# A change to a kernel

A Trainium2 kernel in Tile for eight cores. Each change is traced through the code before it is run; then its result is given, and at the end why.

## The inputs

From the reference program:

~~~python
kernel_name = 'mk_adj_resnorm_d2_adj_256_fabafa'
def setup_float32(seed: int = 0):
    np.random.seed(seed)
    _w = jnp.asarray
    def _rec_inputs():
        import jax
        import jax.numpy as jnp
        _gk = jax.random.key(0)
        x = -0.0002928 + 1 * jax.random.normal(jax.random.fold_in(_gk, 1), (16, 1024, 256), jnp.float32)
        _a = jax.random.bernoulli(jax.random.fold_in(_gk, 2), 0.03125, (1024, 1024))
        _a = jnp.logical_or(_a, jnp.swapaxes(_a, -1, -2))
        _a = jnp.logical_or(_a, jnp.eye(1024, dtype=bool))
        _af = _a.astype(jnp.float32)
        _af = _af * jax.random.uniform(jax.random.fold_in(_gk, 3), (1024, 1024), jnp.float32, 0.05, 5.06092)
        adj = _af
        return x, adj
    x, adj = _rec_inputs()
    def _L0_gnn_setup():
        import jax, jax.numpy as jnp
        import numpy as np
        HEADS = 4
        key = jax.random.key(0)
        k1, k2, k3 = jax.random.split(key, 3)
        B, N, C = (16, 1024, 256)
        x = jax.random.normal(k1, (B, N, C), dtype=jnp.float32)
        para = jnp.ones((1, C, 32, 32), dtype=jnp.float32)
        adj = jax.random.normal(k2, (N, N), dtype=jnp.float32)
        kv_w = jax.random.normal(k3, (C, 2 * C), dtype=jnp.float32) * 0.02
        return {'x': x, 'para': para, 'adj': adj, 'kv_w': kv_w}
    _L0_gnn_all = _L0_gnn_setup()
    _L0_gnn_in = {k: v for k, v in _L0_gnn_all.items() if k in ('para', 'kv_w', )}
    del _L0_gnn_all
    def _L1_gnn_setup():
        import jax, jax.numpy as jnp
        import numpy as np
        EPS = 1e-05
        def _batchnorm(x, gamma, beta):
            mu = jnp.mean(x, axis=0)
            var = jnp.var(x, axis=0)
            return (x - mu) * jax.lax.rsqrt(var + EPS) * gamma + beta
        key = jax.random.key(0)
        ks = jax.random.split(key, 4)
        b, n, d, h, o = (32, 2048, 256, 512, 256)
        features = jax.random.normal(ks[0], (b, n, d), dtype=jnp.float32)
        A = jax.random.uniform(ks[1], (n, n), dtype=jnp.float32)
        lim1 = float(np.sqrt(6.0 / (d + h)))
        W1 = jax.random.uniform(ks[2], (h, d), minval=-lim1, maxval=lim1, dtype=jnp.float32)
        b1 = jnp.zeros((h,), jnp.float32)
        lim2 = float(np.sqrt(6.0 / (h + o)))
        W2 = jax.random.uniform(ks[3], (o, h), minval=-lim2, maxval=lim2, dtype=jnp.float32)
        b2 = jnp.zeros((o,), jnp.float32)
        g1 = jnp.ones((h,), jnp.float32)
        be1 = jnp.zeros((h,), jnp.float32)
        g2 = jnp.ones((o,), jnp.float32)
        be2 = jnp.zeros((o,), jnp.float32)
        return {'features': features, 'A': A, 'W1': W1, 'b1': b1, 'g1': g1, 'be1': be1, 'W2': W2, 'b2': b2, 'g2': g2, 'be2': be2}
    _L1_gnn_all = _L1_gnn_setup()
    _L1_gnn_in = {k: v for k, v in _L1_gnn_all.items() if k in ('W1', 'b1', 'g1', 'be1', 'W2', 'b2', 'g2', 'be2', )}
    del _L1_gnn_all
    return {
        "x": x,
        "adj": adj,
        "L0_gnn_para": _L0_gnn_in["para"],
        "L0_gnn_kv_w": _L0_gnn_in["kv_w"],
        "L1_gnn_W1": _L1_gnn_in["W1"],
        "L1_gnn_b1": _L1_gnn_in["b1"],
        "L1_gnn_g1": _L1_gnn_in["g1"],
        "L1_gnn_be1": _L1_gnn_in["be1"],
        "L1_gnn_W2": _L1_gnn_in["W2"],
        "L1_gnn_b2": _L1_gnn_in["b2"],
        "L1_gnn_g2": _L1_gnn_in["g2"],
        "L1_gnn_be2": _L1_gnn_in["be2"],
    }
def setup_inputs():
    return {k: jnp.asarray(v).astype(jnp.bfloat16) for k, v in setup_float32(0).items()}
~~~

## The kernel

This version passes the check below. Parts that the changes do not touch are left out, as marked.

~~~python
from contextlib import ExitStack
import numpy as np
from concourse import bass, dve_ops, mybir
from concourse.kernels.custom_comms.operand import DstId, remote_transfer
from concourse.libnrt import (
    TRN2_NUM_CORES_PER_NODE,
    PhysicalAddress,
    get_dma_mask_from_physical,
    logical_to_physical_core_id,
)
from concourse.masks import make_identity
NODE = TRN2_NUM_CORES_PER_NODE
BF = mybir.dt.bfloat16
F32 = mybir.dt.float32
ACT = mybir.ActivationFunctionType
ALU = mybir.AluOpType
AX = mybir.AxisListType
B = 2
N = 1024
C = 256
T = 8
H = 4
HD = 64
HID = 512
EPS = 1e-5
FMAX = 3.4028234e38
DEN_LO, DEN_HI = 1e-20, 1e30
SM_SCALE = 1.0 * (1.0 + 1e-6) / (np.sqrt(HD) + 1e-6)
PIECES = (2, 2, 4, 4, 4)
WARM1 = 18
BUDGET, BUDGET1 = 520, 640
FILL = 700
def input_shard_spec():
    return {"x": (("core_a", "core_b", "hbm"), None, None)}
def kernel(tc, ins, outs):
# ... lines 36 to 38 left out
    ET = mybir.EngineType
    with tc.sbuf_pool(name="keep", bufs=1) as keep, ExitStack() as pstack, ExitStack() as astack:
# ... lines 41 to 43 left out
        def misc(shape=(128, 512)):
            return psm.tile(list(shape), F32, name="misc")
        def xtile():
            return psx.tile([128, 2, 512], F32, name="X")
        def otile():
            return pso.tile([128, 2, 512], F32, name="O")
        ident = keep.tile([128, 128], BF, name="ident")
        make_identity(nc, ident[:])
        eps_t = keep.tile([128, 1], F32, name="eps_t")
        nc.vector.memset(eps_t[:], EPS)
        x1 = keep.tile([128, B, T, C], BF, name="x1")
        W1T = keep.tile([128, 2, HID], BF, name="W1T")
        W2T = keep.tile([128, 4, C], BF, name="W2T")
        g1 = keep.tile([128, 4], BF, name="g1")
        be1 = keep.tile([128, 4], BF, name="be1")
        g2 = keep.tile([128, 2], BF, name="g2")
        be2 = keep.tile([128, 2], BF, name="be2")
        hraw = keep.tile([128, 4, B, N], BF, name="hraw")
        st1 = keep.tile([128, 4, 5, 3], F32, name="st1")
        nc.gpsimd.memset(st1[:], float(N))
        with tc.sbuf_pool(name="early", bufs=1) as ep, tc.sbuf_pool(name="work", bufs=2) as wp:
            xs = ep.tile([128, B, T, C], BF, name="xs")
            xT = ep.tile([128, B, 2, N], BF, name="xT")
            adj = ep.tile([128, T, N], BF, name="adj")
            AT = ep.tile([128, T, N], BF, name="AT")
            para = ep.tile([128, 2, N], BF, name="para")
            kvw = ep.tile([128, 2, 2 * C], BF, name="kvw")
            kT = ep.tile([128, B, 2, N], BF, name="kT")
            qT = ep.tile([128, B, 2, N], BF, name="qT")
            va = ep.tile([128, B, T, H, HD + 1], BF, name="va")
            att = ep.tile([128, B, T, C], BF, name="att")
            fs = ep.tile([128, B, T, C], BF, name="fs")
            aggT = ep.tile([128, B, 2, N], BF, name="aggT")
            drow = ep.tile([128, N], F32, name="drow")
            rec = ep.tile([128, B, 4, 2, 2, 2], F32, name="rec")
            nrec = B * 4 * 2 * 2 * 2
            okay = ep.tile([128, nrec], F32, name="okay")
            okn = ep.tile([128, 1], F32, name="okn")
            unsafe = ep.tile([1, 1], mybir.dt.int32, name="unsafe")
            nc.sync.dma_start_transpose(out=xT[:, 0, :, :], in_=x_d[0, :, :])
            nc.scalar.dma_start(out=kvw[:], in_=ins["L0_gnn_kv_w"].rearrange("(k p) o -> p k o", p=128))
            nc.scalar.dma_start(out=xs[:, 0, :, :], in_=x_d[0, :, :].rearrange("(t p) c -> p t c", p=128))
            av = adj_d.rearrange("(t p) m -> p t m", p=128)
            for i in range(4):
                nc.sync.dma_start(out=adj[:, 2 * i : 2 * i + 2, :], in_=av[:, 2 * i : 2 * i + 2, :])
            nc.sync.dma_start_transpose(out=xT[:, 1, :, :], in_=x_d[1, :, :])
            nc.sync.dma_start(
                out=para[:], in_=ins["L0_gnn_para"].rearrange("a (k p) h w -> p (a k) (h w)", p=128)
# ... lines 92 to 103 left out
            invc = ep.tile([128, 128], BF, name="invc")
            nc.vector.memset(invc[:], 1.0 / C)
            onec = ep.tile([128, 1], BF, name="onec")
            nc.vector.memset(onec[:], 1.0)
            warm = fs[:, 0, 0:2, :].rearrange("p t c -> p (t c)")
            nc.gpsimd.memset(warm, 0.0)
            mhalf = ep.tile([128, T], F32, name="mhalf")
            nc.vector.memset(mhalf[:], -0.5)
            ones_f = ep.tile([128, 128], F32, name="ones_f")
            nc.gpsimd.memset(ones_f[:], 1.0)
            nc.gpsimd.memset(va[:, :, :, :, HD : HD + 1], 1.0)
            cn = ep.tile([128, B, T], F32, name="cn")
            ncn = ep.tile([128, B, T], F32, name="ncn")
            nc1 = ep.tile([128, T], F32, name="nc1")
            crow, chalf, W = {}, {}, {}
            def utile(t):
                return hraw[:, t % 4, :, :].rearrange("p b n -> p (b n)").bitcast(F32)
            def mm(out_ap, lhsT, rhs, start, stop):
                nc.tensor.matmul(out_ap, lhsT=lhsT, rhs=rhs, start=start, stop=stop)
            def rowmean(ps_ap, b, hf):
                for k in range(2):
                    mm(ps_ap, invc[:], xT[:, b, k, hf * 512 : (hf + 1) * 512], k == 0, k == 1)
            def colmean(pc, b, neg):
                for t in range(T):
                    for k in range(2):
                        mm(
                            pc[:, t : t + 1], xT[:, b, k, t * 128 : (t + 1) * 128], invc[:, 0:1],
                            t == 0 and k == 0, t == T - 1 and k == 1,
                        )
                nc.vector.tensor_copy(cn[:, b, :], pc[:, 0:T])
                nc.vector.tensor_scalar(out=ncn[:, b, :], in0=pc[:, 0:T], scalar1=neg, scalar2=None, op0=ALU.mult)
            def q_evac(b, ct, n0, n1, ps_ap):
                nc.vector.custom_op(
                    dve_ops.TENSOR_MUL_SAT, out=qT[:, b, ct, n0:n1], in0=ps_ap, in1=para[:, ct, n0:n1], s0=FMAX, s1=0.0
                )
            def kT_mm(ps_ap, b, hp, n0, n1):
                for k in range(2):
                    mm(ps_ap, kvw[:, k, hp * 128 : (hp + 1) * 128], xT[:, b, k, n0:n1], k == 0, k == 1)
            def v_piece(b, t2):
                ps = misc((128, 2, C))
                for i in range(2):
                    for k in range(2):
                        mm(
                            ps[:, i, :], xT[:, b, k, (2 * t2 + i) * 128 : (2 * t2 + i + 1) * 128],
                            kvw[:, k, C : 2 * C], i == 0 and k == 0, i == 1 and k == 1,
                        )
                evac(va[:, b, 2 * t2 : 2 * t2 + 2, :, 0:HD], ps[:].rearrange("p t (h d) -> p t h d", h=H))
                yield 526
            def kT_piece(b, hp, hf):
                ps = misc()
                kT_mm(ps[:], b, hp, hf * 512, hf * 512 + 512)
                evac(kT[:, b, hp, hf * 512 : hf * 512 + 512], ps[:])
                yield 526
            def u0_abs(t):
                u = utile(t)
                nc.scalar.activation(out=u, in_=crow[0][:], func=ACT.Abs, bias=ncn[:, 0, t : t + 1])
                return u, -1.0, 0.0
            def u0_min(t):
                u = utile(t)
                nc.vector.scalar_tensor_tensor(
                    out=u, in0=crow[0][:], scalar=cn[:, 0, t : t + 1], in1=chalf[0][:], op0=ALU.min, op1=ALU.subtract
                )
                return u, 2.0, ncn[:, 0, t : t + 1]
            def w0_sig(u, sc, bias):
                sg = wp.tile([128, N], BF, name="sg", bufs=4)
                nc.scalar.activation(out=sg[:], in_=u, func=ACT.Sigmoid, scale=sc, bias=bias)
                return sg
            def w0_mult(t, sg, eng):
                W[0, t] = wp.tile([128, N], BF, name="W", bufs=9)
                eng.tensor_tensor(out=W[0, t][:], in0=sg[:], in1=adj[:, t, :], op=ALU.mult)
            U1 = {}
            def u1_tile(t, how):
                u = utile(t)
                if how == "pool":
                    nc.gpsimd.tensor_scalar(
                        out=u, in0=crow[1][:], scalar1=cn[:, 1, t : t + 1], scalar2=2.0, op0=ALU.min, op1=ALU.mult
                    )
                    nc.gpsimd.tensor_tensor(out=u, in0=u, in1=crow[1][:], op=ALU.subtract)
                    U1[t] = (u, 0.5, ncn[:, 1, t : t + 1])
                else:
                    nc.scalar.activation(out=u, in_=crow[1][:], func=ACT.Abs, bias=nc1[:, t : t + 1])
                    U1[t] = (u, -0.5, 0.0)
            deg = ep.tile([128, T], F32, name="deg")
            dinv = ep.tile([128, T], F32, name="dinv")
            nd = fs[:, 1, 0:4, :].rearrange("p t (a c) -> p (t a) c", a=2)
            ddm = aggT[:, 1, :, :].rearrange("p d n -> p (d n)").bitcast(F32).rearrange("p (t c) -> p t c", t=T)
            noti = ep.tile([128, 128], BF, name="noti")
            nc.gpsimd.tensor_scalar(out=noti[:], in0=ident[:], scalar1=-1.0, scalar2=1.0, op0=ALU.mult, op1=ALU.add)
            def diag_blocks():
                for t in range(T):
                    blk = AT[:, t, t * 128 : (t + 1) * 128]
                    nc.gpsimd.tensor_tensor(out=nd[:, t, :], in0=blk, in1=noti[:], op=ALU.mult)
                for t in range(T):
                    blk = AT[:, t, t * 128 : (t + 1) * 128]
                    nc.gpsimd.tensor_tensor(out=blk, in0=blk, in1=ident[:], op=ALU.add)
            def degrees():
                pd = misc()
                for t in range(T):
                    for k in range(T):
                        mm(pd[:, t : t + 1], adj[:, k, t * 128 : (t + 1) * 128], onec[:], t == 0 and k == 0, False)
                    for k in range(T):
                        src = nd[:, t, :] if k == t else AT[:, k, t * 128 : (t + 1) * 128]
                        mm(pd[:, t : t + 1], src, onec[:], False, t == T - 1 and k == T - 1)
                    yield 460
                nc.vector.tensor_scalar(out=deg[:], in0=pd[:, 0:T], scalar1=1.0, scalar2=None, op0=ALU.add)
                nc.gpsimd.tensor_tensor(out=dinv[:], in0=deg[:], in1=mhalf[:], op=ALU.pow)
                fill.extend([(0, None)] * 3 + [(1600, dinv_diagonals)])
            def dinv_diagonals():
                for t in range(T):
                    nc.vector.tensor_scalar(
                        out=ddm[:, t, :], in0=ident[:], scalar1=dinv[:, t : t + 1], scalar2=None, op0=ALU.mult
                    )
                dd_done.append(1)
            dd_done = []
            def drow_piece(hf):
                pr = misc()
                for i in range(4):
                    mm(pr[:, i * 128 : (i + 1) * 128], ones_f[:], ddm[:, 4 * hf + i, :], i == 0, i == 3)
                    if i % 2:
                        yield 500
                sl = slice(hf * 512, (hf + 1) * 512)
                nc.vector.tensor_copy(drow[:, sl], pr[:])
            def g1_piece(ct, hf):
                ps = misc()
                sl = slice(hf * 512, (hf + 1) * 512)
                for t in range(T):
                    mm(ps[:], xs[:, 1, t, ct * 128 : (ct + 1) * 128], W[1, t][:, sl], t == 0, t == T - 1)
                    if t % 2 == 1:
                        yield 526
                q_evac(1, ct, hf * 512, hf * 512 + 512, ps[:])
            def agg_mm(ps_ap, b, dt, nh, m0, m1):
                for mt in range(m0, m1):
                    mm(
                        ps_ap, fs[:, b, mt, dt * 128 : (dt + 1) * 128], AT[:, mt, nh * 512 : (nh + 1) * 512],
                        mt == 0, mt == T - 1,
                    )
            def agg_evac(b, dt, nh, ps_ap):
                sl = slice(nh * 512, (nh + 1) * 512)
                nc.vector.tensor_tensor(out=aggT[:, b, dt, sl], in0=ps_ap, in1=drow[:, sl], op=ALU.mult)
            def agg_piece(b, dt, nh):
                ps = misc()
                for m in range(0, T, 2):
                    agg_mm(ps[:], b, dt, nh, m, m + 2)
                    yield 526
                agg_evac(b, dt, nh, ps[:])
            def h_mm(ps_ap, b, ht, nh):
                for k in range(2):
                    mm(ps_ap, W1T[:, k, ht * 128 : (ht + 1) * 128], aggT[:, b, k, nh * 512 : (nh + 1) * 512], k == 0, k == 1)
            def h_piece(b, ht, nh):
                ps = misc()
                h_mm(ps[:], b, ht, nh)
                sl = slice(nh * 512, (nh + 1) * 512)
                evac(hraw[:, ht, b, sl], ps[:])
                yield 526
            hsum = ep.tile([128, 2, 4], F32, name="hsum")
            def h0_sums():
                for ht in range(4):
                    src = hraw[:, ht, 0, :]
                    for i, func in enumerate((ACT.Copy, ACT.Square)):
                        junk = wp.tile([128, N], BF, name="W", bufs=9)
                        nc.scalar.activation(out=junk[:], in_=src, func=func, accum_out=hsum[:, i, ht : ht + 1])
            def h0_stats():
                nc.vector.tensor_scalar(out=st1[:, :, 0, 1], in0=hsum[:, 0, :], scalar1=1.0 / N, scalar2=None, op0=ALU.mult)
                nc.vector.tensor_tensor(out=hsum[:, 0, :], in0=hsum[:, 0, :], in1=st1[:, :, 0, 1], op=ALU.mult)
                nc.vector.tensor_tensor(out=st1[:, :, 0, 2], in0=hsum[:, 1, :], in1=hsum[:, 0, :], op=ALU.subtract)
            def h1_stats(ht, nh, ps):
                nc.vector.bn_stats(st1[:, ht, 1 + 2 * nh : 3 + 2 * nh, :].rearrange("p a k -> p (a k)"), ps)
            def h_last(b, ht, nh):
                ps = bank()
                h_mm(ps[:], b, ht, nh)
                if b == 1:
                    h1_stats(ht, nh, ps[:])
                nc.scalar.copy(out=hraw[:, ht, b, nh * 512 : (nh + 1) * 512], in_=ps[:])
            def ln1_stats(b, nq):
                ts2 = slice(nq * 2, nq * 2 + 2)
                nc.vector.tensor_tensor(out=att[:, b, ts2, :], in0=att[:, b, ts2, :], in1=xs[:, b, ts2, :], op=ALU.add)
                s6 = wp.tile([128, 2, 6], F32, name="s6")
                mv = wp.tile([128, 2, 2], F32, name="mv")
                for i in range(2):
                    nc.vector.bn_stats(s6[:, i, :], att[:, b, nq * 2 + i, :])
                for i in range(2):
                    nc.vector.bn_aggr(mv[:, i, :], s6[:, i, :])
                return mv
            def ln1_apply(b, nq, dst, mv, sc, eng):
                for i in range(2):
                    t = nq * 2 + i
                    eng.tensor_scalar(
                        out=dst[:, b, t, :], in0=att[:, b, t, :], scalar1=mv[:, i, 0:1], scalar2=sc[:, i : i + 1],
                        op0=ALU.subtract, op1=ALU.mult,
                    )
            def ln1(b, nq):
                cell = {}
                def stats():
                    mv = cell["mv"] = ln1_stats(b, nq)
                    ve = wp.tile([128, 2], F32, name="ve")
                    nc.gpsimd.tensor_scalar(out=ve[:], in0=mv[:, :, 1], scalar1=EPS, scalar2=None, op0=ALU.add)
                    rs = cell["rs"] = wp.tile([128, 2], F32, name="rs")
                    nc.gpsimd.tensor_tensor(out=rs[:], in0=ve[:], in1=mhalf[:, 0:2], op=ALU.pow)
                    rd = cell["rd"] = wp.tile([128, 2], F32, name="rd")
                    nc.gpsimd.tensor_tensor(out=rd[:], in0=rs[:], in1=dinv[:, nq * 2 : nq * 2 + 2], op=ALU.mult)
                def apply():
                    ln1_apply(b, nq, fs, cell["mv"], cell["rd"], nc.vector)
                    ln1_apply(b, nq, x1, cell["mv"], cell["rs"], nc.gpsimd)
                return [(1250, stats), (0, None), (0, None), (520, apply)]
            def ln1_last(b, nq):
                mv = ln1_stats(b, nq)
                rs = wp.tile([128, 2], F32, name="rs")
                nc.scalar.activation(out=rs[:], in_=mv[:, :, 1], func=ACT.Sqrt, bias=eps_t[:, 0:1])
                nc.vector.reciprocal(rs[:], rs[:])
                rd = wp.tile([128, 2], F32, name="rd")
                nc.vector.tensor_tensor(out=rd[:], in0=rs[:], in1=dinv[:, nq * 2 : nq * 2 + 2], op=ALU.mult)
                ln1_apply(b, nq, fs, mv, rd, nc.vector)
                ln1_apply(b, nq, x1, mv, rs, nc.gpsimd)
            def check_sums():
                rv = rec[:].rearrange("p b q h j t -> p (b q h j t)")
                nc.vector.tensor_scalar(out=okay[:], in0=rv, scalar1=1.0 / DEN_HI, scalar2=None, op0=ALU.is_ge)
                nc.vector.scalar_tensor_tensor(
                    out=okay[:], in0=rv, scalar=1.0 / DEN_LO, in1=okay[:], op0=ALU.is_le, op1=ALU.mult
                )
                nc.vector.reduce_sum(out=okn[:], in_=okay[:], axis=AX.X)
            def check_total():
                ps = bank()
                mm(ps[0:1, 0:1], ones_f[:, 0:1], okn[:], True, True)
                nc.vector.tensor_scalar(
                    out=unsafe[:], in0=ps[0:1, 0:1], scalar1=-1.0, scalar2=float(128 * nrec), op0=ALU.mult, op1=ALU.add
                )
# ... lines 330 to 343 left out
            def redo_rows(b, t):
                scale = SM_SCALE * (2.0 if b == 0 else 1.0)
                qt = wp.tile([128, 2, 128], BF, name="qt")
                nc.vector.tensor_copy(qt[:], qT[:, b, :, bass.ds(t * 128, 128)])
                for h in range(H):
                    hp, j = h // 2, h % 2
                    pj = slice(j * 64, (j + 1) * 64)
                    mx = wp.tile([128, 2], F32, name="mx")
                    sh = wp.tile([128, 1], F32, name="sh")
                    halves = [bank() for _ in range(2)]
                    P = wp.tile([128, N], BF, name="sg", bufs=4)
# ... lines 355 to 367 left out
                    PT = wp.tile([128, N], BF, name="sg", bufs=4)
# ... lines 369 to 385 left out
                s6 = wp.tile([128, 2, 6], F32, name="s6")
                mv = wp.tile([128, 2, 2], F32, name="mv")
                rs = wp.tile([128, 2], F32, name="rs")
# ... lines 389 to 391 left out
                nc.vector.reciprocal(rs[:, 0:1], rs[:, 0:1])
                nc.vector.tensor_tensor(out=rs[:, 1:2], in0=rs[:, 0:1], in1=dinv[:, bass.ds(t, 1)], op=ALU.mult)
                for dst, i in ((x1, 0), (fs, 1)):
                    nc.vector.tensor_scalar(
                        out=dst[:, b, bass.ds(t, 1), :].rearrange("p a c -> p (a c)"), in0=row, scalar1=mv[:, 0, 0:1],
                        scalar2=rs[:, i : i + 1], op0=ALU.subtract, op1=ALU.mult,
                    )
            groups = [(b, 2 * h2 + i, hp) for b in range(B) for h2 in range(2) for hp in range(2) for i in range(2)]
            units = [g + (mp,) for g in groups for mp in range(4)]
            NU = len(units)
            Xs, Ps, Os = {}, {}, {}
            def S(u):
                b, nq, hp, mp = units[u]
                Xs[u] = xtile()
                for i in range(2):
                    mt = 2 * mp + i
                    for j in range(2):
                        pj = slice(j * 64, (j + 1) * 64)
                        mm(
                            Xs[u][:, j, i * 256 : (i + 1) * 256], kT[pj, b, hp, mt * 128 : (mt + 1) * 128],
                            qT[pj, b, hp, nq * 256 : (nq + 1) * 256], True, True,
                        )
            def EXP(u):
                Ps[u] = wp.tile([128, 2, 512], BF, name="P", bufs=6)
                nc.scalar.activation(
                    out=Ps[u][:], in_=Xs.pop(u)[:], func=ACT.Exp, scale=SM_SCALE * (2.0 if units[u][0] == 0 else 1.0)
                )
            def PV(u):
                b, nq, hp, mp = units[u]
                if (b, nq, hp, mp) == (0, 0, 0, 0) or (b == 1 and mp == 0):
                    Os[0] = otile()
                o, P = Os[0], Ps.pop(u)
                w_ = 4 * (HD + 1)
                r = rec[:, b, nq, hp, :, :]
                to = att[:, b, nq * 2 : nq * 2 + 2, hp * 128 : (hp + 1) * 128].rearrange("p t (j d) -> p j t d", j=2)
                if b == 0:
                    bank_ = (u // 4) % 2
                    for i in range(2):
                        for j in range(2):
                            for nt in range(2):
                                c0_ = (2 * j + nt) * (HD + 1)
                                mm(
                                    o[:, bank_, c0_ : c0_ + HD + 1], P[:, j, i * 256 + nt * 128 : i * 256 + (nt + 1) * 128],
                                    va[:, b, 2 * mp + i, 2 * hp + j, :],
                                    mp == 0 and i == 0 and j == 0 and nt == 0, mp == 3 and i == 1 and j == 1 and nt == 1,
                                )
                    sums = o[:, bank_, 0:w_].rearrange("p (j t d) -> p j t d", j=2, t=2)
                else:
                    for i in range(2):
                        for j in range(2):
                            for nt in range(2):
                                for half in range(2):
                                    pj = slice(half * 64, (half + 1) * 64)
                                    c0_ = (2 * j + nt) * (HD + 1)
                                    mm(
                                        o[:, half, c0_ : c0_ + HD + 1],
                                        P[pj, j, i * 256 + nt * 128 : i * 256 + (nt + 1) * 128],
                                        va[pj, b, 2 * mp + i, 2 * hp + j, :],
                                        mp == 0 and i == 0 and j == 0 and nt == 0,
                                        mp == 3 and i == 1 and j == 1 and nt == 1,
                                    )
                if mp == 3:
                    if b == 1:
                        ob = wp.tile([128, w_], F32, name="ob")
                        nc.vector.tensor_copy(ob[:], o[:, 1, 0:w_])
                        os_ = wp.tile([128, 2, 2, HD + 1], F32, name="os")
                        nc.vector.tensor_tensor(
                            out=os_[:].rearrange("p j t d -> p (j t d)"), in0=o[:, 0, 0:w_], in1=ob[:], op=ALU.add
                        )
                        sums = os_[:]
                    nc.vector.reciprocal(r, sums[:, :, :, HD])
                    nc.vector.tensor_tensor(
                        out=to, in0=sums[:, :, :, 0:HD], in1=r.unsqueeze(3).broadcast_to([128, 2, 2, HD]), op=ALU.mult
                    )
                    if hp == 1 and (b, nq) != (1, 3):
                        fill.extend(ln1(b, nq))
            ABS0, ORDER0 = (0, 3, 6), (0, 2, 1, 3, 5, 4, 6, 7)
            with tc.manual_schedule(engines={ET.PE, ET.Activation, ET.DVE}):
                nc.scalar.activation(out=nc1[:, 0:1], in_=eps_t[:], func=ACT.Sigmoid)
                wps = otile()
                cps = misc()
                for i in range(8):
                    mm(wps[:, 0, :], warm[:, 0:128], warm, i == 0, i == 7)
                colmean(cps, 0, -1.0)
                c0, k0 = xtile(), xtile()
                for hf in range(2):
                    rowmean(c0[:, hf, :], 0, hf)
                crow[0] = wp.tile([128, N], F32, name="crow", bufs=1)
                chalf[0] = wp.tile([128, N], F32, name="chalf", bufs=1)
                nc.scalar.copy(out=crow[0][:], in_=c0[:].rearrange("p h n -> p (h n)"))
                for hf in range(2):
                    kT_mm(k0[:, hf, :], 0, 0, hf * 512, hf * 512 + 512)
                wps = otile()
                for i in range(10):
                    mm(wps[:, 0, :], warm[:, 0:128], warm, i == 0, i == 9)
                u, sg = {}, {}
                u[0] = u0_abs(0)
                nc.vector.tensor_copy(kT[:, 0, 0, :], k0[:].rearrange("p h n -> p (h n)"))
                nc.vector.tensor_scalar(out=chalf[0][:], in0=crow[0][:], scalar1=0.5, scalar2=None, op0=ALU.mult)
                u[1] = u0_min(1)
                sg[0] = w0_sig(*u[0])
# ... lines 493 to 512 left out
                w0_mult(7, sg[7], nc.vector)
                ga = xtile()
                gb = [misc() for _ in range(2)]
                acc = [[ga[:, 0, :], ga[:, 1, :]], [gb[0][:], gb[1][:]]]
                for i, t in enumerate(ORDER0):
                    for ct in range(2):
                        for hf in range(2):
                            mm(
                                acc[ct][hf], xs[:, 0, t, ct * 128 : (ct + 1) * 128],
                                W[0, t][:, hf * 512 : (hf + 1) * 512], i == 0, i == T - 1,
# ... lines 523 to 528 left out
                evac_on_act = False
                def evac(out_ap, ps):
                    def on_act():
                        nc.scalar.copy(out=out_ap, in_=ps)
                    if evac_on_act and not act_jobs:
                        act_jobs.append(on_act)
                    else:
                        nc.vector.tensor_copy(out_ap, ps)
                def flush_act():
                    for j in act_jobs:
                        j()
                    act_jobs.clear()
                fill, act_jobs = [], []
                bg = []
                def mean1():
                    pc = misc()
                    colmean(pc, 1, -0.5)
                    nc.vector.tensor_scalar(out=nc1[:], in0=cn[:, 1, :], scalar1=-1.0, scalar2=None, op0=ALU.mult)
                    yield 400
                    crow[1] = wp.tile([128, N], F32, name="crow", bufs=1)
                    chalf[1] = wp.tile([128, N], F32, name="chalf", bufs=1)
                    for hf in range(2):
                        pc = misc()
                        sl = slice(hf * 512, hf * 512 + 512)
                        for k in range(2):
                            mm(pc[:], invc[:], xT[:, 1, k, sl], k == 0, k == 1)
                        nc.vector.tensor_copy(crow[1][:, sl], pc[:])
                        yield 526
                    nc.vector.tensor_scalar(out=chalf[1][:], in0=crow[1][:], scalar1=0.5, scalar2=None, op0=ALU.mult)
                for t2 in range(4):
                    bg.append((0, 2 * (t2 // 2), v_piece(0, t2)))
                bg.append((0, 4, mean1()))
                for hf in range(2):
                    bg.append((0, 4, kT_piece(0, 1, hf)))
                bg.append((4, 8, degrees()))
                for hf in range(2):
                    bg.append((0, 22, kT_piece(1, 0, hf)))
                for hf in range(2):
                    bg.append((14, 24, drow_piece(hf), lambda: dd_done))
                for t2 in range(4):
                    bg.append((10, 26, v_piece(1, t2)))
                for hf in range(2):
                    bg.append((24, 28 + 16 * hf, g1_piece(0, hf), lambda: len(w1_done) == T))
                    if hf == 0:
                        for h2 in range(2):
                            bg.append((24, 36, kT_piece(1, 1, h2)))
                    bg.append((24, 36 + 16 * hf, g1_piece(1, hf), lambda: len(w1_done) == T))
                for nh in range(2):
                    for dt in range(2):
                        bg.append((38, NU, agg_piece(0, dt, nh)))
                for nh in range(2):
                    for ht in range(4):
                        bg.append((38, NU, h_piece(0, ht, nh)))
                budget = 0.0
                def pull(u, add):
                    nonlocal budget
                    budget = min(budget + add, 1500)
                    while bg and (bg[0][1] <= u or (budget > 0 and bg[0][0] <= u)):
                        if len(bg[0]) > 3 and not bg[0][3]():
                            if bg[0][1] > u:
                                break
                            while not bg[0][3]():
                                f = fill.pop(0)[1]
                                if f:
                                    f()
                        try:
                            budget -= next(bg[0][2])
                        except StopIteration:
                            bg.pop(0)
                fbudget = 0.0
                def refill(add):
                    nonlocal fbudget
                    fbudget = min(fbudget + add, 2000)
                    while fill and fbudget > 0:
                        cost, f = fill.pop(0)
                        if f is None:
                            break
                        f()
                        fbudget -= cost
                def u1_half(t, hf):
                    sl = slice(hf * 512, (hf + 1) * 512)
                    if hf == 0:
                        U1[t] = (utile(t), 1.0, ncn[:, 1, t : t + 1])
                    nc.vector.scalar_tensor_tensor(
                        out=U1[t][0][:, sl], in0=crow[1][:, sl], scalar=cn[:, 1, t : t + 1], in1=chalf[1][:, sl],
                        op0=ALU.min, op1=ALU.subtract,
                    )
                    if hf == 1:
                        u1_done.add(t)
                def tanh1(t):
                    uu, sc, bias = U1[t]
                    TH[t] = wp.tile([128, N], F32, name="th")
                    nc.scalar.activation(out=TH[t][:], in_=uu, func=ACT.Tanh, scale=sc, bias=bias)
                    fill[:0] = [(660, lambda hf=hf: w1_half(t, hf)) for hf in range(2)]
                def w1_half(t, hf):
                    sl = slice(hf * 512, (hf + 1) * 512)
                    if hf == 0:
                        W[1, t] = wp.tile([128, N], BF, name="W", bufs=9)
                    nc.vector.scalar_tensor_tensor(
                        out=W[1, t][:, sl], in0=TH[t][:, sl], scalar=1.0, in1=adj[:, t, sl], op0=ALU.add, op1=ALU.mult
                    )
                    if hf == 1:
                        w1_done.add(t)
                TH, w1_done, u1_done = {}, set(), set()
                how1 = ("dve", "dve", "pool", "dve", "pool", "act", "pool", "dve")
                when1 = {10: 0, 12: 1, 14: 2, 16: 3, 18: 4, 20: 5, 24: 6, 26: 7}
                diag_blocks()
                for u in range(0, NU + 2, 2):
                    if u == NU:
                        break
                    if u in (6, 12, 16):
                        u1_tile({6: 2, 12: 4, 16: 6}[u], "pool")
                    t = when1.get(u + 4)
                    if t is not None and how1[t] == "dve":
                        fill[:0] = [(660, lambda t=t, hf=hf: u1_half(t, hf)) for hf in range(2)]
                    if u < NU:
                        EXP(u)
                    if u in when1:
                        t = when1[u]
                        if how1[t] == "act":
                            u1_tile(t, "act")
                        while not (how1[t] != "dve" or t in u1_done) or len(TH) - len(w1_done) > 1:
                            f = fill.pop(0)[1]
                            if f:
                                f()
# ... lines 654 to 660 left out
                    refill(2 * FILL)
                    pull(u, 2 * BUDGET if u < 28 else 2 * BUDGET1)
                    if u < NU:
                        EXP(u + 1)
# ... lines 665 to 670 left out
                flush_act()
                for _, f in fill:
                    if f:
                        f()
                PV(NU - 1)
                for i, e in enumerate(bg):
                    for _ in e[2]:
                        pass
# ... lines 679 to 684 left out
                astack.close()
                ps8 = pstack.enter_context(tc.psum_pool(name="ps8", bufs=8, reuse_waits="tile"))
                def bank(shape=(128, 512)):
                    return ps8.tile(list(shape), F32, name="bank")
                def keep_warm(n):
                    ps = bank()
                    for i in range(n):
                        mm(ps[:], ident[:], adj[:, 0, 0:512], i == 0, i == n - 1)
# ... lines 693 to 717 left out
        def exchange(st, nt, name):
            trip = keep.tile([128, nt, 3], F32, name=f"trip{name}")
# ... lines 720 to 722 left out
            slots = keep.tile([128, 8, nt, 3], F32, name=f"slots{name}")
# ... lines 724 to 729 left out
            gm = keep.tile([128, nt, 2], F32, name=f"gm{name}")
# ... lines 731 to 733 left out
        def scale_shift(gm, g, be, nt, name):
            sd = keep.tile([128, nt], F32, name=f"sd{name}")
            nc.scalar.activation(out=sd[:], in_=gm[:, :, 1], func=ACT.Sqrt, bias=eps_t[:, 0:1])
            nc.vector.reciprocal(sd[:], sd[:])
            s = keep.tile([128, nt], F32, name=f"s{name}")
            tn = keep.tile([128, nt], F32, name=f"t{name}")
            nc.vector.tensor_tensor(out=s[:], in0=sd[:], in1=g[:], op=ALU.mult)
            nc.vector.tensor_tensor(out=tn[:], in0=gm[:, :, 0], in1=s[:], op=ALU.mult)
            nc.vector.tensor_tensor(out=tn[:], in0=tn[:], in1=be[:], op=ALU.subtract)
            return s, tn
        gm1 = exchange(st1[:], 4, "a")
        s1, tn1 = scale_shift(gm1, g1, be1, 4, "a")
        with tc.sbuf_pool(name="late", bufs=1) as lp, tc.sbuf_pool(name="lw", bufs=4) as lw:
            npc = len(PIECES)
            off = [sum(PIECES[:i]) for i in range(npc)]
            near = [lp.tile([128, 3, PIECES[i], C], BF, name=f"near{i}") for i in range(npc)]
            far = [lp.tile([128, 4, PIECES[i], C], BF, name=f"far{i}") for i in range(npc)]
            hr = lp.tile([128, 4, B, N], BF, name="hr")
            oraw = lp.tile([128, 2, B * N], BF, name="oraw")
            yT = lp.tile([128, 2, B * N], BF, name="yT")
            fin = [lp.tile([128, PIECES[i], C], BF, name=f"fin{i}") for i in range(npc)]
            st2 = lp.tile([128, 2, 4, 6], F32, name="st2")
            hv = hraw[:].rearrange("p h b n -> p h (b n)")
            hrv = hr[:].rearrange("p h b n -> p h (b n)")
            t1 = keep.tile([128, 4], F32, name="t1")
# ... lines 759 to 798 left out
            ) as cc:
                with tc.manual_schedule(engines={ET.PE, ET.Activation, ET.DVE}):
                    def y_part(k0, k1, ot):
                        sl = slice(k0 * 256, k1 * 256)
                        nc.vector.tensor_scalar(
                            out=yT[:, ot, sl], in0=oraw[:, ot, sl], scalar1=s2[:, ot : ot + 1],
                            scalar2=tn2[:, ot : ot + 1], op0=ALU.mult, op1=ALU.subtract,
                        )
                    def y_rows(k):
                        for i in range(2):
                            for ot in range(2):
                                nc.tensor.matmul(
                                    pairs[k][:, i, ot * 128 : (ot + 1) * 128],
                                    lhsT=yT[:, ot, (2 * k + i) * 128 : (2 * k + i + 1) * 128], rhs=ident[:], start=False,
                                    stop=(i == 1 and ot == 1),
                                )
                    def stats(k):
                        s6 = lw.tile([128, 2, 6], F32, name="s6l")
                        mv = lw.tile([128, 2, 2], F32, name="mvl")
                        sd = lw.tile([128, 2], F32, name="sdl")
                        for i in range(2):
                            nc.vector.bn_stats(s6[:, i, :], pairs[k][:, i, :])
                        for i in range(2):
                            nc.vector.bn_aggr(mv[:, i, :], s6[:, i, :])
                        nc.scalar.activation(out=sd[:], in_=mv[:, :, 1], func=ACT.Sqrt, bias=eps_t[:, 0:1])
                        cell[k] = mv, sd
                    def apply(k):
# ... lines 826 to 828 left out
                        nm = lw.tile([128, 2], F32, name="nml")
# ... lines 830 to 875 left out
            def put(i, ranks):
                for r in ranks:
                    src = fin[i][:] if r == 0 else near[i][:, r - 1, :, :] if r < 4 else far[i][:, r - 4, :, :]
                    nc.sync.dma_start(out=ov[:, r, off[i] : off[i] + PIECES[i], :], in_=src)
# ... lines 880 to 890 left out
def recv_total(arm, ranks):
    lg0 = arm.logical % NODE - arm.logical % 8
    dst = logical_to_physical_core_id(lg0, arm.node_id_4, trn_type="TRN2")
    total = 0
    for r in ranks:
        src = logical_to_physical_core_id(lg0 + r, arm.node_id_4, trn_type="TRN2")
        total += bin(get_dma_mask_from_physical(src, dst)).count("1")
    return total
~~~

## The check

Each version is built for the chip and then run in the instruction-level simulator with its race detector on. The run must end, and the outputs must be finite and agree with the reference within bounds. A version can fail by a data race, a semaphore race, a deadlock, NaN or inf, wrong values, a read of memory that it has not written, or a refusal by the build. The simulator fills memory that was never written with NaN and refuses most reads of bytes that still belong to an earlier tile. Tile gives a tile its slot at its first write; tiles of one tag take their slots in the order in which the code first writes them, while other ready work may be reordered; a deadlock over slots is found when the kernel is built.

## Change 1, to the kernel above

~~~diff
--- before.py
+++ after.py
@@ -116,8 +116,11 @@
             ncn = ep.tile([128, B, T], F32, name="ncn")
             nc1 = ep.tile([128, T], F32, name="nc1")
             crow, chalf, W = {}, {}, {}
+            SLOT1 = (0, 1, 2, 0, 1, 3, 0, 1)
             def utile(t):
                 return hraw[:, t % 4, :, :].rearrange("p b n -> p (b n)").bitcast(F32)
+            def utile1(t):
+                return utile(SLOT1[t])
             def mm(out_ap, lhsT, rhs, start, stop):
                 nc.tensor.matmul(out_ap, lhsT=lhsT, rhs=rhs, start=start, stop=stop)
             def rowmean(ps_ap, b, hf):
@@ -141,14 +144,16 @@
                     mm(ps_ap, kvw[:, k, hp * 128 : (hp + 1) * 128], xT[:, b, k, n0:n1], k == 0, k == 1)
             def v_piece(b, t2):
                 ps = misc((128, 2, C))
+                v_mm(b, t2, ps)
+                evac(va[:, b, 2 * t2 : 2 * t2 + 2, :, 0:HD], ps[:].rearrange("p t (h d) -> p t h d", h=H))
+                yield 526
+            def v_mm(b, t2, ps):
                 for i in range(2):
                     for k in range(2):
                         mm(
                             ps[:, i, :], xT[:, b, k, (2 * t2 + i) * 128 : (2 * t2 + i + 1) * 128],
                             kvw[:, k, C : 2 * C], i == 0 and k == 0, i == 1 and k == 1,
                         )
-                evac(va[:, b, 2 * t2 : 2 * t2 + 2, :, 0:HD], ps[:].rearrange("p t (h d) -> p t h d", h=H))
-                yield 526
             def kT_piece(b, hp, hf):
                 ps = misc()
                 kT_mm(ps[:], b, hp, hf * 512, hf * 512 + 512)
@@ -173,7 +178,7 @@
                 eng.tensor_tensor(out=W[0, t][:], in0=sg[:], in1=adj[:, t, :], op=ALU.mult)
             U1 = {}
             def u1_tile(t, how):
-                u = utile(t)
+                u = utile1(t)
                 if how == "pool":
                     nc.gpsimd.tensor_scalar(
                         out=u, in0=crow[1][:], scalar1=cn[:, 1, t : t + 1], scalar2=2.0, op0=ALU.min, op1=ALU.mult
@@ -418,47 +423,33 @@
                 )
             def PV(u):
                 b, nq, hp, mp = units[u]
-                if (b, nq, hp, mp) == (0, 0, 0, 0) or (b == 1 and mp == 0):
+                if mp == 0:
                     Os[0] = otile()
                 o, P = Os[0], Ps.pop(u)
                 w_ = 4 * (HD + 1)
                 r = rec[:, b, nq, hp, :, :]
                 to = att[:, b, nq * 2 : nq * 2 + 2, hp * 128 : (hp + 1) * 128].rearrange("p t (j d) -> p j t d", j=2)
-                if b == 0:
-                    bank_ = (u // 4) % 2
-                    for i in range(2):
-                        for j in range(2):
-                            for nt in range(2):
+                for i in range(2):
+                    for j in range(2):
+                        for nt in range(2):
+                            for half in range(2):
+                                pj = slice(half * 64, (half + 1) * 64)
                                 c0_ = (2 * j + nt) * (HD + 1)
                                 mm(
-                                    o[:, bank_, c0_ : c0_ + HD + 1], P[:, j, i * 256 + nt * 128 : i * 256 + (nt + 1) * 128],
-                                    va[:, b, 2 * mp + i, 2 * hp + j, :],
-                                    mp == 0 and i == 0 and j == 0 and nt == 0, mp == 3 and i == 1 and j == 1 and nt == 1,
+                                    o[:, half, c0_ : c0_ + HD + 1],
+                                    P[pj, j, i * 256 + nt * 128 : i * 256 + (nt + 1) * 128],
+                                    va[pj, b, 2 * mp + i, 2 * hp + j, :],
+                                    mp == 0 and i == 0 and j == 0 and nt == 0,
+                                    mp == 3 and i == 1 and j == 1 and nt == 1,
                                 )
-                    sums = o[:, bank_, 0:w_].rearrange("p (j t d) -> p j t d", j=2, t=2)
-                else:
-                    for i in range(2):
-                        for j in range(2):
-                            for nt in range(2):
-                                for half in range(2):
-                                    pj = slice(half * 64, (half + 1) * 64)
-                                    c0_ = (2 * j + nt) * (HD + 1)
-                                    mm(
-                                        o[:, half, c0_ : c0_ + HD + 1],
-                                        P[pj, j, i * 256 + nt * 128 : i * 256 + (nt + 1) * 128],
-                                        va[pj, b, 2 * mp + i, 2 * hp + j, :],
-                                        mp == 0 and i == 0 and j == 0 and nt == 0,
-                                        mp == 3 and i == 1 and j == 1 and nt == 1,
-                                    )
                 if mp == 3:
-                    if b == 1:
-                        ob = wp.tile([128, w_], F32, name="ob")
-                        nc.vector.tensor_copy(ob[:], o[:, 1, 0:w_])
-                        os_ = wp.tile([128, 2, 2, HD + 1], F32, name="os")
-                        nc.vector.tensor_tensor(
-                            out=os_[:].rearrange("p j t d -> p (j t d)"), in0=o[:, 0, 0:w_], in1=ob[:], op=ALU.add
-                        )
-                        sums = os_[:]
+                    ob = wp.tile([128, w_], F32, name="ob")
+                    nc.vector.tensor_copy(ob[:], o[:, 1, 0:w_])
+                    os_ = wp.tile([128, 2, 2, HD + 1], F32, name="os")
+                    nc.vector.tensor_tensor(
+                        out=os_[:].rearrange("p j t d -> p (j t d)"), in0=o[:, 0, 0:w_], in1=ob[:], op=ALU.add
+                    )
+                    sums = os_[:]
                     nc.vector.reciprocal(r, sums[:, :, :, HD])
                     nc.vector.tensor_tensor(
                         out=to, in0=sums[:, :, :, 0:HD], in1=r.unsqueeze(3).broadcast_to([128, 2, 2, HD]), op=ALU.mult
@@ -481,9 +472,12 @@
                 nc.scalar.copy(out=crow[0][:], in_=c0[:].rearrange("p h n -> p (h n)"))
                 for hf in range(2):
                     kT_mm(k0[:, hf, :], 0, 0, hf * 512, hf * 512 + 512)
-                wps = otile()
-                for i in range(10):
-                    mm(wps[:, 0, :], warm[:, 0:128], warm, i == 0, i == 9)
+                k1 = otile()
+                for hf in range(2):
+                    kT_mm(k1[:, hf, :], 0, 1, hf * 512, hf * 512 + 512)
+                vx = xtile()
+                for t2 in range(2):
+                    v_mm(0, t2, vx[:, t2, :].rearrange("p (t c) -> p t c", t=2))
                 u, sg = {}, {}
                 u[0] = u0_abs(0)
                 nc.vector.tensor_copy(kT[:, 0, 0, :], k0[:].rearrange("p h n -> p (h n)"))
@@ -515,6 +509,20 @@
                 gb = [misc() for _ in range(2)]
                 acc = [[ga[:, 0, :], ga[:, 1, :]], [gb[0][:], gb[1][:]]]
                 for i, t in enumerate(ORDER0):
+                    if i == 5:
+                        nc.scalar.copy(out=kT[:, 0, 1, :], in_=k1[:].rearrange("p h n -> p (h n)"))
+                        nc.scalar.copy(
+                            out=va[:, 0, 0:4, :, 0:HD], in_=vx[:].rearrange("p a (t h d) -> p (a t) h d", t=2, h=H)
+                        )
+                        pc = otile()[:, 0, 0:T]
+                        colmean(pc, 1, -0.5)
+                        nc.vector.tensor_scalar(out=nc1[:], in0=cn[:, 1, :], scalar1=-1.0, scalar2=None, op0=ALU.mult)
+                        c1 = otile()
+                        for hf in range(2):
+                            rowmean(c1[:, hf, :], 1, hf)
+                        crow[1] = wp.tile([128, N], F32, name="crow", bufs=1)
+                        chalf[1] = wp.tile([128, N], F32, name="chalf", bufs=1)
+                        nc.scalar.copy(out=crow[1][:], in_=c1[:].rearrange("p h n -> p (h n)"))
                     for ct in range(2):
                         for hf in range(2):
                             mm(
@@ -540,39 +548,21 @@
                     act_jobs.clear()
                 fill, act_jobs = [], []
                 bg = []
-                def mean1():
-                    pc = misc()
-                    colmean(pc, 1, -0.5)
-                    nc.vector.tensor_scalar(out=nc1[:], in0=cn[:, 1, :], scalar1=-1.0, scalar2=None, op0=ALU.mult)
-                    yield 400
-                    crow[1] = wp.tile([128, N], F32, name="crow", bufs=1)
-                    chalf[1] = wp.tile([128, N], F32, name="chalf", bufs=1)
-                    for hf in range(2):
-                        pc = misc()
-                        sl = slice(hf * 512, hf * 512 + 512)
-                        for k in range(2):
-                            mm(pc[:], invc[:], xT[:, 1, k, sl], k == 0, k == 1)
-                        nc.vector.tensor_copy(crow[1][:, sl], pc[:])
-                        yield 526
-                    nc.vector.tensor_scalar(out=chalf[1][:], in0=crow[1][:], scalar1=0.5, scalar2=None, op0=ALU.mult)
-                for t2 in range(4):
-                    bg.append((0, 2 * (t2 // 2), v_piece(0, t2)))
-                bg.append((0, 4, mean1()))
-                for hf in range(2):
-                    bg.append((0, 4, kT_piece(0, 1, hf)))
-                bg.append((4, 8, degrees()))
+                for t2 in range(2, 4):
+                    bg.append((0, t2, v_piece(0, t2)))
                 for hf in range(2):
                     bg.append((0, 22, kT_piece(1, 0, hf)))
+                bg.append((2, 22, degrees()))
+                for t2 in range(4):
+                    bg.append((6, 24, v_piece(1, t2)))
                 for hf in range(2):
-                    bg.append((14, 24, drow_piece(hf), lambda: dd_done))
-                for t2 in range(4):
-                    bg.append((10, 26, v_piece(1, t2)))
+                    bg.append((12, 26, drow_piece(hf), lambda: dd_done))
                 for hf in range(2):
-                    bg.append((24, 28 + 16 * hf, g1_piece(0, hf), lambda: len(w1_done) == T))
+                    bg.append((18, 29 + 15 * hf, g1_piece(0, hf), lambda: len(w1_done) == T))
                     if hf == 0:
                         for h2 in range(2):
-                            bg.append((24, 36, kT_piece(1, 1, h2)))
-                    bg.append((24, 36 + 16 * hf, g1_piece(1, hf), lambda: len(w1_done) == T))
+                            bg.append((18, 36, kT_piece(1, 1, h2)))
+                    bg.append((18, 36 + 16 * hf, g1_piece(1, hf), lambda: len(w1_done) == T))
                 for nh in range(2):
                     for dt in range(2):
                         bg.append((38, NU, agg_piece(0, dt, nh)))
@@ -608,7 +598,7 @@
                 def u1_half(t, hf):
                     sl = slice(hf * 512, (hf + 1) * 512)
                     if hf == 0:
-                        U1[t] = (utile(t), 1.0, ncn[:, 1, t : t + 1])
+                        U1[t] = (utile1(t), 1.0, ncn[:, 1, t : t + 1])
                     nc.vector.scalar_tensor_tensor(
                         out=U1[t][0][:, sl], in0=crow[1][:, sl], scalar=cn[:, 1, t : t + 1], in1=chalf[1][:, sl],
                         op0=ALU.min, op1=ALU.subtract,
@@ -630,14 +620,24 @@
                     if hf == 1:
                         w1_done.add(t)
                 TH, w1_done, u1_done = {}, set(), set()
-                how1 = ("dve", "dve", "pool", "dve", "pool", "act", "pool", "dve")
-                when1 = {10: 0, 12: 1, 14: 2, 16: 3, 18: 4, 20: 5, 24: 6, 26: 7}
+                how1 = ("act", "dve", "pool", "dve", "dve", "pool", "dve", "dve")
+                when1 = {2: 0, 4: 1, 6: 2, 8: 3, 10: 4, 12: 5, 14: 6, 16: 7}
+                fill.append(
+                    (
+                        620,
+                        lambda: nc.vector.tensor_scalar(
+                            out=chalf[1][:], in0=crow[1][:], scalar1=0.5, scalar2=None, op0=ALU.mult
+                        ),
+                    )
+                )
+                for hf in range(2):
+                    fill.append((660, lambda hf=hf: u1_half(1, hf)))
+                u1_tile(2, "pool")
+                u1_tile(5, "pool")
                 diag_blocks()
                 for u in range(0, NU + 2, 2):
                     if u == NU:
                         break
-                    if u in (6, 12, 16):
-                        u1_tile({6: 2, 12: 4, 16: 6}[u], "pool")
                     t = when1.get(u + 4)
                     if t is not None and how1[t] == "dve":
                         fill[:0] = [(660, lambda t=t, hf=hf: u1_half(t, hf)) for hf in range(2)]
~~~

### Trace

1. The diff in order, without judgement.
- `SLOT1`, `utile1`: new mapping of the batch-1 `u` tiles onto four `hraw` slots.
- `v_piece` is split into `v_mm` plus the evacuation.
- `u1_tile` and `u1_half` use `utile1`.
- `PV`: both batches use the two-half form, with a new `otile()` at each `mp == 0`, and `ob`/`os` for both.
- Prologue: the second warm block gives way to `k1 = otile()` and `vx = xtile()`.
- At `i == 5` of the `ORDER0` loop: ACT copies of `k1` and `vx`, `colmean` and `rowmean` of batch 1 in `otile()`, and tiles `crow[1]` and `chalf[1]`.
- `mean1` and three early kinds of `bg` entry go; the windows change.
- `how1`, `when1` change; three entries go into `fill`; `u1_tile(2)` and `u1_tile(5)` move before the loop; the in-loop pool calls go.

2. `SLOT1 = (0, 1, 2, 0, 1, 3, 0, 1)`. Is a `u` tile overwritten before its tanh? Slot 0 holds tiles 0, 3, 6, with tanh at u = 2, 8, 14. The DVE writes of 3 and 6 enter `fill` at u = 4 and 10, after the preceding tanh. Slot 1 holds 1, 4, 7, with tanh at 4, 10, 16; the writes of 4 and 7 enter at 6 and 12. Slots 2 and 3 hold only tiles 2 and 5, written by the Pool after batch 0's last uses of those `hraw` ranges, a dependency Tile tracks. `h_piece` writes `hraw` from u = 38. The mapping holds.

3. `v_mm` into `vx[:, t2, :]`: each `t2` is 512 fp32, one bank, with start on its first matmul and stop on its last. The ACT copy views `vx` as four t by four heads by 64, matching `va[:, 0, 0:4, :, 0:HD]`. The ones column was set by the memset of `va`. PSUM to bf16 SBUF is legal on ScalarE.

4. `PV`: do the halves collide? Half 0 reads partitions 0–63 and writes bank 0 of `o`; half 1 reads 64–127 and writes bank 1. The PSUM page of the Trainium skill says that different row tiles must not share a bank at once, and here they do not. Each bank gets one start, at i = j = nt = 0 of mp = 0, and 4 × 65 = 260 columns fit in 512. The later groups' first writes find clear bits and overwrite. At mp = 3 DVE copies bank 1 and adds bank 0, with only one PSUM input in each instruction. All eight groups of each batch obtain `Os[0]` at mp = 0, so no stale handle remains.

5. Prologue slots: can the new X and O tiles form a cycle? The pool lines are left out, so the buffer counts are unknown; the tightest reading is two X and one O. `k1` follows `wps`, which no one reads. `vx` follows `c0`, whose ACT copy into `crow[0]` is earlier. `ga` follows `k0`, whose DVE copy is earlier. `pc` needs the ACT copy of `k1`, placed just before it; `c1` needs the two DVE reads of `pc`, which are emitted inside `colmean`. ACT and DVE wait there on earlier work only. No cycle appears.

6. `crow[1]` has one slot with `crow[0]`; its batch-0 readers all precede the copy. `crow[1]` is written immediately by `nc.scalar.copy`. `nc1` and `cn` are written before it in `colmean` and the line after. `chalf[1]`, in contrast, is only named at i = 5. The removed `mean1` wrote it at its end; the sole new writer is the lambda appended to `fill` with cost 620.

7. `degrees` now has window (2, 22): is `dinv` written before `ln1` reads it? Budget by hand: u = 0 adds 1040, spent on the two `v_piece`s, leaving -12. At u = 2 both `kT_piece`s leave -24. At u = 4, three yields of 460 leave -364; u = 6 two yields, -244; u = 8 two, -124; u = 10 the eighth leaves 456, and the generator finishes, emitting `dinv`. The first `ln1` is queued by `PV(11)`, whose group (0, 0, 1) ends at unit 11. The write comes first, if narrowly.

8. `v_piece(0, 3)` has deadline 3, but by the sum in step 7 it is emitted at u = 0, ahead of the units that use t = 6 and 7. `g1_piece` remains guarded by `len(w1_done) == T`.

9. Now who writes `chalf[1]` before its first read? Before the loop, `fill` is [chalf lambda, `u1_half(1, 0)`, `u1_half(1, 1)`]. `u1_tile` for 2 and 5 on the Pool reads only `crow[1]` and `cn`; `diag_blocks` does not pop `fill`.

At u = 0 the unchanged line runs: `t = when1.get(u + 4)`. With the new `when1`, key 4 maps to 1, and `how1[1]` is "dve". So `fill[:0] = [(660, lambda t=t, hf=hf: u1_half(t, hf)) for hf in range(2)]` executes, and it inserts at the front.

The list becomes [`u1_half(1, 0)`, `u1_half(1, 1)`, chalf lambda, `u1_half(1, 0)`, `u1_half(1, 1)`].

10. Does anything pop the chalf lambda first? Every printed consumer takes `fill.pop(0)`: `refill`, the `pull` guard, and the tanh loop. `EXP(0)` does not touch `fill`; u = 0 is not in `when1`. `refill(2 * FILL)` gives 1400: `u1_half(1, 0)` leaves 740, `u1_half(1, 1)` leaves 80, and only then the lambda runs. Lines 654–660 are left out, but an extra refill there would still take the front first.

So the first `scalar_tensor_tensor` reads `chalf[1][:, 0:512]`, and the second `[:, 512:1024]`, before any instruction has written the tile. In the kernel before the change the earliest such insertion was at u = 6, with `mean1` due by u = 4, so this ordering was covered there.

11. Could the read be harmless? Tag "chalf" has `bufs=1`, so `chalf[1]` has no other place than the bytes of `chalf[0]`, and it gets its slot only at its first write. DVE is manually scheduled, so the lambda cannot be moved ahead. The second pair of `u1_half(1)` calls would rewrite slot 1 with right values, usually before tanh at u = 4, so final numbers could even be good. The read itself remains: bytes of an earlier tile, or never-written bytes.

12. Weighing: slots, PSUM groups, `dinv` and `va` close. The early read of `chalf[1]` at u = 0 is fixed by program order and met on every schedule. The forecast is a refused read of memory that does not yet hold this tile; a build refusal of the same read is the nearest alternative.

Verdict before the run: it reads memory that it has not written, or goes out of bounds (chance of passing: 5 in 100).

### Result

The version read memory that it had not written, or went out of bounds.

~~~text
concourse.bass_interp.WorkerFailure: Worker process crashed during simulation: 1 (exit code 1), 2 (exit code 1), 3 (exit code 1), 4 (exit code 1), 5 (exit code 1), 6 (exit code 1), 7 (exit code 1), 8 (exit code 1)
Worker 1 raised RuntimeError: Attempt to read data for sbuf tensor chalf_335 (id: 64) accessed memory that's potentially conflicting with
- chalf_222 (line 471, id: 46)
(The other workers' errors are in this exception's `raised`, and on stderr.)
~~~

## Trying a fix

Steps 9 to 11 found it: chalf_335 is `chalf[1]`, read by `u1_half(1, 0)` before its lambda runs; chalf_222 (line 471) is `chalf[0]`, in the tag's single slot. The repair writes `chalf[1]` before the loop and queues tile 1's halves once, at u = 0.

~~~diff
--- before.py
+++ after.py
@@ -623,14 +623,5 @@
                 how1 = ("act", "dve", "pool", "dve", "dve", "pool", "dve", "dve")
                 when1 = {2: 0, 4: 1, 6: 2, 8: 3, 10: 4, 12: 5, 14: 6, 16: 7}
-                fill.append(
-                    (
-                        620,
-                        lambda: nc.vector.tensor_scalar(
-                            out=chalf[1][:], in0=crow[1][:], scalar1=0.5, scalar2=None, op0=ALU.mult
-                        ),
-                    )
-                )
-                for hf in range(2):
-                    fill.append((660, lambda hf=hf: u1_half(1, hf)))
+                nc.vector.tensor_scalar(out=chalf[1][:], in0=crow[1][:], scalar1=0.5, scalar2=None, op0=ALU.mult)
                 u1_tile(2, "pool")
                 u1_tile(5, "pool")
~~~

The DVE now writes all of `chalf[1]` in program order before any `u1_half`, after the last reader of `chalf[0]`. The insertion at u = 0 supplies both halves of tile 1, before its tanh at u = 4. No duplicate remains that could overwrite tile 4 in slot 1. The wait on the ACT copy of `crow[1]` depends only on earlier work. The main risk is a second fault in the new PSUM order, which the early crash hid. Chance of passing: 82 in 100.

The patched version passed the check.

The pass confirms the cure: the write of `chalf[1]` now precedes the loop, and each half of tile 1 is queued once. The patched version was not run on a chip. The patch gives up only the deferral through `fill`. The forecast's "could overwrite tile 4 in slot 1" likely names the wrong tile: if each `tanh1` comes before its `refill`, the duplicate would hit tile 7. The early write and the removal of the queued pair were not run separately.

## Why change 1 failed

The check's stated rule decides: the simulator refuses most reads of bytes that still belong to an earlier tile, this one among them, and a tile gets its slot at its first write.

A chip (not run) would compute tile 1 from batch 0's halves. The queued second pair likely runs too late for `tanh1(1)`; that call is left out.

The trace in hindsight. Steps 9 and 10 decided it: the front insertion and the count 1400, 740, 80 agree with the code and the message. Step 10's "Every printed consumer takes `fill.pop(0)`" leaves out the final `for _, f in fill:`, which does not pop; it runs after the loop and also starts at the front, so the finding stands.

Step 11 is probably false in "usually before tanh at u = 4". After the lambda the fill budget is 80 - 620 = -540, and u = 2 raises it to 860. If `tanh1(0)` is called before that `refill`, its two `w1_half` entries go to the front and take 1320, leaving -460. At u = 4 tile 1 is already in `u1_done`, so the waiting loop does not pop for it, and tile 3's pair goes ahead as well. The second pair then follows `tanh1(1)`. The call's place is left out, so this is likely, not certain.

The message settles step 11's alternative: an earlier tile's bytes. Step 2 counts one write per tile and misses the appended second pair for tile 1, which also writes slot 1. If each `tanh1` call precedes its `refill`, the same count runs that pair's first half at u = 14, after both writes of tile 7 and before its tanh at u = 16, so "The mapping holds" is probably false for the failing version; the patched version drops that pair.

Step 5 rested on unseen pool sizes; the patched version's pass settles its cycle question for the build.

To carry over. When a tile's first write is moved into a deferred work queue, check every insertion at the front of that queue and run the first pops by hand, to see that no reader of the tile overtakes its only writer.
